# Rescheduling of the final combine (weight, multiply, add), the attention normalisation steps and the output-scatter issue in a fused mLSTM and MoE block

A Trainium2 kernel in raw Bass, reviewed for correctness before it was run.

## The reference

~~~python
import numpy as np
import jax
import jax.numpy as jnp
def _softmax(x, axis=-1):
    return jax.nn.softmax(x, axis=axis)
def _gelu(x):
    return jax.nn.gelu(x, approximate=True)
def _silu(x):
    return jax.nn.silu(x)
def _sigmoid(x):
    return jax.nn.sigmoid(x)
def _layernorm(x, axis=-1, eps=1e-05):
    m = jnp.mean(x, axis=axis, keepdims=True)
    v = jnp.var(x, axis=axis, keepdims=True)
    return (x - m) / jnp.sqrt(v + eps)
def _scatter_add(tgt, idx, src, axis=0):
    return tgt.at[idx].add(src)
def _segment_sum(src, seg, n):
    return jax.ops.segment_sum(src, seg, n)
kernel_name = 'mk_recurrent_d1_jaxref_r8_2b962f'
def setup_inputs(seed: int=0):
    np.random.seed(seed)
    _w = jnp.asarray
    def _L0_attn_setup():
        import jax, jax.numpy as jnp
        import numpy as np
        import math
        EPS = 1e-08
        B, S, D = (2, 256, 128)
        NH = 4
        DH = D // NH
        BLK = 4
        NQKV = D // BLK
        def _headwise(x, w):
            b, s, _ = x.shape
            xr = x.reshape(b, s, NQKV, BLK)
            y = jnp.einsum('bshi,hoi->bsho', xr, w)
            return y.reshape(b, s, -1)
        def _parallel_stabilized(q, k, v, ig, fg, eps=EPS):
            b, nh, s, dh = q.shape
            log_fg = jax.nn.log_sigmoid(fg)
            cs = jnp.concatenate([jnp.zeros((b, nh, 1, 1), q.dtype), jnp.cumsum(log_fg, axis=-2)], axis=-2)
            diff = cs - jnp.swapaxes(cs, -2, -1)
            ltr = jnp.tril(jnp.ones((s, s), dtype=bool))
            log_fg_mat = jnp.where(ltr[None, None], diff[:, :, 1:, 1:], -jnp.inf)
            log_D = log_fg_mat + jnp.swapaxes(ig, -2, -1)
            max_log_D = jnp.max(log_D, axis=-1, keepdims=True)
            D_mat = jnp.exp(log_D - max_log_D)
            qk = jnp.einsum('bnsd,bntd->bnst', q, k / math.sqrt(dh))
            C = qk * D_mat
            sum_C_abs = jnp.abs(jnp.sum(C, axis=-1, keepdims=True))
            normaliser = jnp.maximum(sum_C_abs, jnp.exp(-max_log_D))
            C_norm = C / (normaliser + eps)
            return jnp.einsum('bnst,bntd->bnsd', C_norm, v)
        def _multihead_layernorm(h, ln_w, eps=1e-05):
            mean = jnp.mean(h, axis=-1, keepdims=True)
            var = jnp.var(h, axis=-1, keepdims=True)
            hn = (h - mean) / jnp.sqrt(var + eps)
            gamma = (1.0 + ln_w).reshape(NH, DH)
            return hn * gamma[None, :, None, :]
        key = jax.random.key(seed)
        ks = jax.random.split(key, 8)
        std = math.sqrt(2.0 / (5.0 * BLK))
        x = jax.random.normal(ks[0], (B, S, D), dtype=jnp.float32)
        wq = jax.random.normal(ks[1], (NQKV, BLK, BLK), dtype=jnp.float32) * std
        wk = jax.random.normal(ks[2], (NQKV, BLK, BLK), dtype=jnp.float32) * std
        wv = jax.random.normal(ks[3], (NQKV, BLK, BLK), dtype=jnp.float32) * std
        gstd = math.sqrt(2.0 / (5.0 * 3 * D))
        wi = jax.random.normal(ks[4], (NH, 3 * D), dtype=jnp.float32) * gstd
        bi = jax.random.normal(ks[5], (NH,), dtype=jnp.float32)
        wf = jax.random.normal(ks[6], (NH, 3 * D), dtype=jnp.float32) * gstd
        bf = jnp.linspace(3.4, 6.0, NH, dtype=jnp.float32)
        ln_w = jnp.zeros((D,), dtype=jnp.float32)
        return {'x': x, 'wq': wq, 'wk': wk, 'wv': wv, 'wi': wi, 'bi': bi, 'wf': wf, 'bf': bf, 'ln_w': ln_w}
    _L0_attn_in = _L0_attn_setup()
    def _L0_ffn_setup():
        import jax, jax.numpy as jnp
        import numpy as np
        DIM = 128
        HIDDEN = 512
        E = 8
        B, S = (2, 512)
        key = jax.random.key(seed)
        ks = jax.random.split(key, 8)
        sd = 1.0 / np.sqrt(DIM)
        sh = 1.0 / np.sqrt(HIDDEN)
        return {'x': jax.random.normal(ks[0], (B, S, DIM), dtype=jnp.float32), 'router_w': jax.random.uniform(ks[1], (DIM, E), jnp.float32, -sd, sd), 'router_b': jax.random.uniform(ks[2], (E,), jnp.float32, -sd, sd), 'w1': jax.random.uniform(ks[3], (E, DIM, 2 * HIDDEN), jnp.float32, -sd, sd), 'b1': jax.random.uniform(ks[4], (E, 2 * HIDDEN), jnp.float32, -sd, sd), 'w2': jax.random.uniform(ks[5], (E, HIDDEN, DIM), jnp.float32, -sh, sh), 'b2': jax.random.uniform(ks[6], (E, DIM), jnp.float32, -sh, sh)}
    _L0_ffn_in = _L0_ffn_setup()
    _d = {'L0_attn_x': _L0_attn_in['x'], 'L0_attn_wq': _L0_attn_in['wq'], 'L0_attn_wk': _L0_attn_in['wk'], 'L0_attn_wv': _L0_attn_in['wv'], 'L0_attn_wi': _L0_attn_in['wi'], 'L0_attn_bi': _L0_attn_in['bi'], 'L0_attn_wf': _L0_attn_in['wf'], 'L0_attn_bf': _L0_attn_in['bf'], 'L0_attn_ln_w': _L0_attn_in['ln_w'], 'L0_ffn_router_w': _L0_ffn_in['router_w'], 'L0_ffn_router_b': _L0_ffn_in['router_b'], 'L0_ffn_w1': _L0_ffn_in['w1'], 'L0_ffn_b1': _L0_ffn_in['b1'], 'L0_ffn_w2': _L0_ffn_in['w2'], 'L0_ffn_b2': _L0_ffn_in['b2']}
    _x0 = _d['L0_attn_x']
    _d['L0_attn_x'] = jax.random.normal(jax.random.fold_in(jax.random.key(seed), 1), (16, 256, 128), dtype=_x0.dtype)
    del _x0
    return _d
def reference(L0_attn_x, L0_attn_wq, L0_attn_wk, L0_attn_wv, L0_attn_wi, L0_attn_bi, L0_attn_wf, L0_attn_bf, L0_attn_ln_w, L0_ffn_router_w, L0_ffn_router_b, L0_ffn_w1, L0_ffn_b1, L0_ffn_w2, L0_ffn_b2):
    def _L0_attn_ref(x, wq, wk, wv, wi, bi, wf, bf, ln_w):
        import jax, jax.numpy as jnp
        import numpy as np
        import math
        EPS = 1e-08
        B, S, D = (2, 256, 128)
        NH = 4
        DH = D // NH
        BLK = 4
        NQKV = D // BLK
        def _headwise(x, w):
            b, s, _ = x.shape
            xr = x.reshape(b, s, NQKV, BLK)
            y = jnp.einsum('bshi,hoi->bsho', xr, w)
            return y.reshape(b, s, -1)
        def _parallel_stabilized(q, k, v, ig, fg, eps=EPS):
            b, nh, s, dh = q.shape
            log_fg = jax.nn.log_sigmoid(fg)
            cs = jnp.concatenate([jnp.zeros((b, nh, 1, 1), q.dtype), jnp.cumsum(log_fg, axis=-2)], axis=-2)
            diff = cs - jnp.swapaxes(cs, -2, -1)
            ltr = jnp.tril(jnp.ones((s, s), dtype=bool))
            log_fg_mat = jnp.where(ltr[None, None], diff[:, :, 1:, 1:], -jnp.inf)
            log_D = log_fg_mat + jnp.swapaxes(ig, -2, -1)
            max_log_D = jnp.max(log_D, axis=-1, keepdims=True)
            D_mat = jnp.exp(log_D - max_log_D)
            qk = jnp.einsum('bnsd,bntd->bnst', q, k / math.sqrt(dh))
            C = qk * D_mat
            sum_C_abs = jnp.abs(jnp.sum(C, axis=-1, keepdims=True))
            normaliser = jnp.maximum(sum_C_abs, jnp.exp(-max_log_D))
            C_norm = C / (normaliser + eps)
            return jnp.einsum('bnst,bntd->bnsd', C_norm, v)
        def _multihead_layernorm(h, ln_w, eps=1e-05):
            mean = jnp.mean(h, axis=-1, keepdims=True)
            var = jnp.var(h, axis=-1, keepdims=True)
            hn = (h - mean) / jnp.sqrt(var + eps)
            gamma = (1.0 + ln_w).reshape(NH, DH)
            return hn * gamma[None, :, None, :]
        b, s, d = x.shape
        q = _headwise(x, wq).reshape(b, s, NH, DH).transpose(0, 2, 1, 3)
        k = _headwise(x, wk).reshape(b, s, NH, DH).transpose(0, 2, 1, 3)
        v = _headwise(x, wv).reshape(b, s, NH, DH).transpose(0, 2, 1, 3)
        gate_in = jnp.concatenate([x, x, x], axis=-1)
        ig = (gate_in @ wi.T + bi).transpose(0, 2, 1)[..., None]
        fg = (gate_in @ wf.T + bf).transpose(0, 2, 1)[..., None]
        h_tilde = _parallel_stabilized(q, k, v, ig, fg)
        h = _multihead_layernorm(h_tilde, ln_w)
        return h.transpose(0, 2, 1, 3).reshape(b, s, d)
    def _L0_ffn_ref(x, router_w, router_b, w1, b1, w2, b2):
        import jax, jax.numpy as jnp
        import numpy as np
        DIM = 128
        HIDDEN = 512
        E = 8
        B, S = (2, 512)
        logits = jnp.einsum('bsd,de->bse', x, router_w) + router_b
        probs = jax.nn.softmax(logits, axis=-1)
        top1 = jnp.argmax(probs, axis=-1)
        out = jnp.zeros_like(x)
        for i in range(E):
            h = jnp.einsum('bsd,df->bsf', x, w1[i]) + b1[i]
            a, g = jnp.split(h, 2, axis=-1)
            y = jnp.einsum('bsh,hd->bsd', a * jax.nn.sigmoid(g), w2[i]) + b2[i]
            out = out + jnp.where((top1 == i)[..., None], y, 0.0)
        return out
    x = L0_attn_x
    xn = _layernorm(x, axis=-1)
    s = _L0_attn_ref(xn, L0_attn_wq, L0_attn_wk, L0_attn_wv, L0_attn_wi, L0_attn_bi, L0_attn_wf, L0_attn_bf, L0_attn_ln_w)
    g = _silu(_L0_ffn_ref(xn, L0_ffn_router_w, L0_ffn_router_b, L0_ffn_w1, L0_ffn_b1, L0_ffn_w2, L0_ffn_b2))
    x = x + s * g
    return x
_drawn_inputs = setup_inputs
def setup_inputs(seed=0):
    import zlib
    import numpy as np
    out = dict(_drawn_inputs(seed))
    spreads = {'L0_attn_ln_w': (0.0, 0.8)}
    factors = {'L0_attn_bi': 8.0,
     'L0_attn_wf': 8.0,
     'L0_attn_bf': 2.699,
     'L0_ffn_b1': 6.952,
     'L0_ffn_b2': 4.356}
    for name, (base, spread) in spreads.items():
        noise = np.random.default_rng([zlib.crc32(name.encode()), seed]).standard_normal(out[name].shape)
        drawn = base * np.exp(spread * noise) if base else spread * noise
        out[name] = jnp.asarray(drawn.astype(out[name].dtype))
    for name, factor in factors.items():
        out[name] = (out[name] * factor).astype(out[name].dtype)
    return out
~~~

## The kernel before

This version passed the check below.

Parts that the change does not touch are left out, as marked.

~~~python
import itertools
from contextlib import ExitStack
import concourse.bass as bass
from concourse import mybir
F32 = mybir.dt.float32
F32R = mybir.dt.float32r
BF16 = mybir.dt.bfloat16
I32 = mybir.dt.int32
ALU = mybir.AluOpType
ACT = mybir.ActivationFunctionType
AX = mybir.AxisListType
P = 128
def mlstm_moe_block(nc, x, wq, wk, wv, wi, bi, wf, bf, ln_w, router_w, router_b, w1, b1, w2, b2, out):
    B, S, D = x.shape
    NTOK = B * S
    T = NTOK // P
    NH = bi.shape[0]
    DH = D // NH
    DA = DH + 1
    E = w1.shape[0]
    H2 = w1.shape[2]
    HID = H2 // 2
    HC = HID // P
    R = B * NH
    NBLK = T + E - 1
    NX = 4
    CH = 3
    DW = D + 1
    assert NBLK % CH == 0 and S == 2 * P and D == P and R == 64
    NCH = NBLK // CH
    XG = 8
    TG = T // XG
    NV = (T + 2) // 3
    DVE_VL = (3, 5, 7, 8, 10)
    GS = 8
    FORGET = 3
    PICK_BANK = (2, 3, 3, 4)
    PICK_COL = (0, 0, S, 0)
    NBS = B // 4
    NEG = -1.0e30
    GROUPS = [(0, 8), (8, 8)]
    NQ = 4
    SMALL_STEPS = NQ + 19
    NSTEPS = SMALL_STEPS + NQ
    SQUARES_AT = {6: (0, 1), 7: (2,), 9: (3,), 14: (4, 5), 15: (6,)}
    NORM_ATT = {7: 1, 8: 1, 9: 1, 10: 1, 11: 7, 12: 6, 13: 3, 14: 4, 15: 1}
    NORM_FFN = {0: (0, 0, 1), 1: (0, 1, 1), 2: (0, 1, 1), 3: (0, 1, 1), 4: (1, 2, 2), 5: (1, 2, 2), 6: (1, 2, 2), 7: (1, 2, 1),
                8: (0, 1, 1), 9: (0, 1, 1)}
    LOADS_S = {8: (0, 1, 2, 3), 9: (4, 5, 6), 10: (7, 8, 9), 11: (10, 11), 12: (12,)}
    NSLOT = 10
    NSS = 4
    COMBINE_AT = [max(18 + c, CH * c + 5) for c in range(NCH - 1)]
    SCAT_AT = [t * 14 // T for t in range(T)]
    GT = T // 2
    QT = GT // NQ
    EPS_LN = 1e-5
    EPS_N = 1e-8
    NL = E + 2 * NH
    VL = D + NL
    BIG = 3.0e38
    xs_dram = nc.dram_tensor("xs_sorted", (NBLK * P, DW), F32).ap()
    ss_dram = nc.dram_tensor("s_sorted", (NBLK * P, 2 * D), F32).ap()
    nrow_dram = nc.dram_tensor("negated_rows", (E, H2), F32).ap()
    x_t = x.rearrange("b (k p) d -> p (b k) d", p=P)
    out_rows = out.rearrange("b s d -> (b s) d")
    ctx = ExitStack()
    with ctx:
        def sb(name, shape, dt=F32):
            return ctx.enter_context(nc.sbuf_tensor(name, shape, dt))
        def sem(name):
            return ctx.enter_context(nc.semaphore(name))
        qk = sb("qk", [P, 2 * NTOK])
        xnT = qk[:, 0:NTOK]
        x_sb = qk[:, NTOK:2 * NTOK].rearrange("p (t d) -> p t d", t=T)
        sx = qk[:, :].rearrange("p (t n d) -> p t n d", t=T, n=2)
        def slot(q):
            return QT * (q // 2) + (T // 2) * (q % 2)
        def srows(q):
            return sx[:, slot(q):slot(q) + QT, 0, :].rearrange("p t (h d) -> p t h d", h=NH)
        xw = sb("xw", [P, T, DW])
        xn = xw[:, :, 0:D]
        yall = xw[:, :, :].rearrange("p t d -> p (t d)")[:, 0:NSLOT * CH * D].rearrange("p (i n d) -> p i n d", i=NSLOT, n=CH)
        u_all = sb("u_all", [P, T, NH, DA])
        w1_sb = sb("w1_sb", [P, E, H2])
        wc = sb("wc", [P, 3, H2])
        xsT = sb("xsT", [P, 2, D])
        w2_sb = sb("w2_sb", [P, E * HC * D])
        xs_sb = sb("xs_sb", [P, NX, CH, DW])
        ident = sb("ident", [P, P])
        ident_bf = sb("ident_bf", [P, P], BF16)
        tril = sb("tril", [P, P], BF16)
        ones_bf = sb("ones_bf", [P, P], BF16)
        zeros = sb("zeros", [P, S])
        block4 = sb("block4", [P, P])
        center = sb("center", [P, NH, DH])
        spread = sb("spread", [P, NH, DA])
        triones = sb("triones", [P, S])
        maskn = sb("maskn", [P, NH, P], BF16)
        desc8 = sb("desc8", [P, E])
        blk_start = sb("blk_start", [P, NBLK])
        nat = sb("nat", [P, 3, 4])
        wqk = sb("wqk", [P, P])
        wvl = sb("wvl", [P, VL])
        rb_sb = sb("rb_sb", [P, NL])
        gamma = sb("gamma", [P, D])
        b2_sb = sb("b2_sb", [P, E, D])
        b2_flat = b2_sb[:, :, :].rearrange("p e d -> p (e d)")
        stats = sb("stats", [P, T, 6])
        mv = sb("mv", [P, T, 2])
        NR = 64
# ... lines 111 to 152 left out
        cflat = cm[:, :, :, :, :].rearrange("p i h m s -> p (i h m s)")
        ss = cflat.rearrange("p (i n k d) -> p i n k d", i=NSS, n=CH, k=2)
        lgt = cflat[:, 0:T * NL].rearrange("p (t c) -> p t c", c=NL)
        gtok = cflat[:, 512:1152].rearrange("p (n k r) -> p n k r", n=5, r=R)
# ... lines 157 to 174 left out
        head_bank = ctx.enter_context(nc.psum_tensor("head_bank", [P, NH, 512], F32))
        bank = [ctx.enter_context(nc.psum_tensor(f"bank{i}", [P, 512], F32)) for i in (0, 1, 6, 7)]
        bank[2:2] = [head_bank[:, h, :] for h in range(NH)]
        xT_bank = [bank[i] for i in (0, 1, 6, 7)]
        NQA = 6
# ... lines 180 to 222 left out
        s_ye = sem("s_ye")
        s_ssl = [sem(f"s_ssl{c}") for c in range(NCH)]
        s_ost = [sem(f"s_ost{i}") for i in range(NCH - NSLOT + 1)]
        s_ss = sem("s_ss")
        s_ssf = sem("s_ssf")
# ... lines 228 to 287 left out
        NSMALL = 7
# ... lines 289 to 292 left out
        def _(sp):
# ... lines 294 to 316 left out
            def load_s(c):
                if c >= NSS:
                    sp.wait_ge(s_cb, c - NSS + 1)
                sp.dma_start(ss[:, c % NSS, :, :, :].rearrange("p n k d -> p n (k d)"),
                             ss_dram[c * CH * P:(c + 1) * CH * P, :].rearrange("(n p) d -> p n d", p=P)).then_inc(s_ssl[c], 16)
            def load_x(q, done):
                sp.dma_start(sx[:, slot(q):slot(q) + QT, 1, :], x_t[:, q * QT:(q + 1) * QT, :]).then_inc(done, 16)
# ... lines 324 to 329 left out
            sp.wait_ge(s_scat, 16 * T)
            for c in range(NCH):
                if c >= NX:
                    sp.wait_ge(s_xsp, (c - NX + 1) * CH)
                    sp.wait_ge(s_idx, c - NX + 1)
                sp.dma_start(xs_sb[:, c % NX, :, :],
                             xs_dram[c * CH * P:(c + 1) * CH * P, :].rearrange("(n p) d -> p n d", p=P)).then_inc(s_xs[c % NX], 16)
                if c == NX - 1:
                    sp.wait_ge(s_sc, B)
                    for q in range(6, 8):
                        load_x(q, s_xr[2])
                if c == 8:
                    sp.wait_ge(s_ss, 16 * T)
                    sp.wait_ge(s_ut, B)
                for i in LOADS_S.get(c, ()):
                    load_s(i)
            for i in range(NCH - NSLOT + 1):
                sp.wait_ge(s_ost[i], 16 * CH * (1 if i < NCH - NSLOT else NSLOT))
        @block.gpsimd
        def _(pool):
# ... lines 350 to 381 left out
                pool.wait_ge(s_rsq, g + 1)
                for t in (GS * g + 3, GS * g + 6, GS * g + 7):
                    pool.tensor_scalar(xn[:, t, :], x_sb[:, t, :], rstd[:, t:t + 1], nmr[:, t:t + 1],
                                       ALU.mult, ALU.add).then_inc(s_xnp, 1)
            normalised(0)
            pool.wait_ge(s_pz, 2)
            for x in range(2):
                for n in range(3):
                    q0 = 12 * x + 4 * n
                    cells = pick[:, :, n, :].rearrange("p j (i q) -> p j i q", q=32)[:, :, :, q0:q0 + NH]
                    pool.tensor_copy(cells, ident[:, R * x:R * (x + 1)].rearrange("p (h j i) -> p j i h", h=NH, i=4)).then_inc(s_pick, 1)
            pool.memset(u_all[:, :, :, DH - 1:DH], 1.0).then_inc(s_uones, 1)
            pool.memset(triones[:, :], 1.0).then_inc(s_tri, 1)
            pool.memset(maskn[:, :, :], 0.0).then_inc(s_maskc, 1)
            pool.memset(tril[:, :], 1.0).then_inc(s_cnt0, 1)
            pool.memset(ones_bf[:, :], 1.0).then_inc(s_cnt0, 1)
            normalised(1)
            pool.wait_ge(s_tri, 1)
            pool.affine_select(out=triones[:, 0:P], in_=triones[:, 0:P], compare_op=ALU.is_ge, fill=0.0,
                               base=0, pattern=[[1, P]], channel_multiplier=-1).then_inc(s_tri, 1)
            pool.wait_ge(s_cnt0, 2)
            pool.affine_select(out=tril[:, :], in_=tril[:, :], compare_op=ALU.is_ge, fill=0.0,
                               base=-1, pattern=[[1, P]], channel_multiplier=-1).then_inc(s_cnt0, 1)
            pool.iota(desc8[:, :], [[-1, E]], base=E, channel_multiplier=0,
                      allow_small_or_imprecise_dtypes=True).then_inc(s_cnt0, 1)
            pool.iota(blk_start[:, :], [[P, NBLK]], base=0, channel_multiplier=0,
                      allow_small_or_imprecise_dtypes=True).then_inc(s_cnt0, 1)
            pool.iota(blk_pos[:, :], [[P, NBLK]], base=0, channel_multiplier=1,
                      allow_small_or_imprecise_dtypes=True).then_inc(s_cnt0, 1)
            normalised(2)
            pool.wait_ge(s_maskc, 1)
            pool.affine_select(out=maskn[:, :, :], in_=maskn[:, :, :], compare_op=ALU.is_ge, fill=NEG,
                               base=0, pattern=[[0, NH], [1, P]], channel_multiplier=-1).then_inc(s_maskc, 1)
            pool.tensor_copy(ident_bf[:, :], ident[:, :]).then_inc(s_maskc, 1)
            normalised(3)
            pool.memset(xsT[:, :, :], 1.0).then_inc(s_xone, 1)
            pool.wait_ge(s_small, 16 * 4)
            pool.tensor_scalar(gamma[:, :], gamma[:, :], 1.0, None, ALU.add).then_inc(s_gamma, 1)
            pool.wait_ge(s_nr, 16)
            pool.wait_ge(s_w1, 16 * E)
            for e in range(E):
                pool.dma_start(w1_sb[0:P - 1, e, :], nrow_dram[e:e + 1, :].partition_broadcast(P - 1),
                               accum_op=ALU.add).then_inc(s_sub, 16)
            pool.wait_ge(s_id, 1)
            pool.wait_ge(s_fill, 32)
            pool.wait_ge(s_pos, 1)
            for t in range(T):
                if SCAT_AT[t] != (SCAT_AT[t - 1] if t else 0):
                    pool.wait_ge(s_sc, SCAT_AT[t])
                pool.indirect_dma_start(xs_dram, bass.IndirectOffsetOnAxis(ap=pos[:, t:t + 1], axis=0),
                                        xw[:, t, :], None).then_inc(s_scat, 16)
            pool.wait_ge(s_ssf, 16)
            for t in range(T):
                q = t // QT
                pool.wait_ge(s_xr[(0, 0, 0, 0, 1, 1, 2, 2)[q]], (64, 64, 64, 64, 32, 32, 32, 32)[q])
                pool.wait_ge(s_norm, NSTEPS * (q // NQ) + SMALL_STEPS + q % NQ + 1)
                pool.indirect_dma_start(ss_dram, bass.IndirectOffsetOnAxis(ap=pos[:, t:t + 1], axis=0),
                                        sx[:, slot(q) + t % QT, :, :].rearrange("p n d -> p (n d)"), None).then_inc(s_ss, 16)
            for c in range(NCH):
                for n in range(CH):
                    j = CH * c + n
                    if c < NCH - 1:
                        pool.wait_ge(s_cb, c + 1)
                    else:
                        pool.wait_ge(s_cb, NCH + n)
                    pool.wait_ge(s_idx, c + 1)
                    pool.indirect_dma_start(out_rows, bass.IndirectOffsetOnAxis(ap=idx[:, j:j + 1], axis=0),
                                            yall[:, c % NSLOT, n, :], None, bounds_check=NTOK - 1, oob_is_err=False).then_inc(s_ost[min(c, NCH - NSLOT)], 16)
        @block.scalar
        def _(act):
            act.dma_start(nat[:, 2, :], wv.rearrange("h o i -> (h o) i")).then_inc(s_wsmall, 16)
            act.dma_start(gates_raw[0:NH, :], wf).then_inc(s_wsmall, 16)
            act.dma_start(gates_raw[NH:2 * NH, :], wi).then_inc(s_wsmall, 16)
            act.dma_start(wvl[:, D:D + E], router_w).then_inc(s_wsmall, 16)
            act.dma_start(nat[:, 0, :], wq.rearrange("h o i -> (h o) i")).then_inc(s_wsmall, 16)
            act.dma_start(nat[:, 1, :], wk.rearrange("h o i -> (h o) i")).then_inc(s_wsmall, 16)
            def rsqrt_start(g):
                gt = slice(GS * g, GS * (g + 1))
                act.wait_ge(s_var, g + 1)
                act.activation(ra[:, gt], veps[:, gt], ACT.Sqrt).then_inc(s_y0, 1)
            def normalised(g):
                act.wait_ge(s_rsq, g + 1)
                for t in (GS * g + 1, GS * g + 2, GS * g + 5):
                    act.activation(xn[:, t, :], x_sb[:, t, :], ACT.Identity, scale=rstd[:, t:t + 1],
                                   bias=nmr[:, t:t + 1]).then_inc(s_xna, 1)
            def xT_copy(q):
                act.wait_ge(s_xT, q + 1)
                act.activation(xnT[:, q * 512:(q + 1) * 512], xT_bank[q % 4][:, :], ACT.Copy).then_inc(s_xTe, 1)
            def evac_vl(c):
                n = min(3, T - 3 * c)
                act.wait_ge(s_vl, c + 1)
                src = bank[2 + c % 4][:, 0:n * VL].rearrange("p (t c) -> p t c", c=VL)
                act.activation(lgt[:, 3 * c:3 * c + n, :], src[:, :, D:VL], ACT.Copy)
                act.activation(u_all[:, 3 * c:3 * c + n, :, 0:DH - 1],
                               src[:, :, 0:D].rearrange("p t (h d) -> p t h d", h=NH)[:, :, :, 0:DH - 1], ACT.Copy).then_inc(s_vla, 1)
            act.preload_act_table_set("sqrt_and_others")
            rsqrt_start(0)
            normalised(0)
            for n, v in ((0, router_b), (E, bf), (E + NH, bi)):
                act.dma_start(rb_sb[:, n:n + v.shape[0]], v.partition_broadcast(P)).then_inc(s_small, 16)
            act.dma_start(gamma[:, :], ln_w.partition_broadcast(P)).then_inc(s_small, 16)
            act.wait_ge(s_wT, 1)
            act.activation(wvl[:, 0:D], bank[4][:, P:2 * P], ACT.Copy).then_inc(s_wts, 1)
            act.activation(wvl[:, D + E:VL], bank[4][:, 2 * P:2 * P + 2 * NH], ACT.Copy).then_inc(s_wts, 1)
            act.activation(wqk[:, :], bank[4][:, 0:P], ACT.Copy, scale=float(DH) ** -0.5).then_inc(s_wts, 1)
            rsqrt_start(1)
            xT_copy(0)
            xT_copy(1)
            normalised(1)
            evac_vl(0)
            act.wait_ge(s_lr, 16)
            act.activation(last_rows, last_rows, ACT.Copy, scale=-1.0).then_inc(s_neg, 1)
            rsqrt_start(2)
            xT_copy(2)
            xT_copy(3)
            evac_vl(1)
            normalised(2)
            evac_vl(2)
# ... lines 500 to 561 left out
                act.activation(wc[:, j % 3, HID:H2], w1_sb[:, bass.ds(e, 1), HID:H2], ACT.Copy).then_inc(s_wc, 1)
            def evac_xs(j):
                act.wait_ge(s_xsp, j + 1)
                if j >= 2:
                    act.wait_ge(s_h, j - 1)
                act.activation(xsT[0:P - 1, j % 2, :], bank[4 if j else 0][0:P - 1, 0:P], ACT.Copy).then_inc(s_xse, 1)
            def gate(j):
                act.wait_ge(s_hg, j + 1)
                if j >= 2:
                    act.wait_ge(s_uu, j - 1)
                act.activation(sg[:, j % 2, :, :].rearrange("p c t -> p (c t)"), bank[2 * (j % 2) + 1][:, :],
                               ACT.Tanh, scale=0.5).then_inc(s_th, 1)
            def squares(q):
                act.wait_ge(s_sc, 4 * (q // 2 + 1))
                act.wait_ge(s_oe, 2 * (q + 1))
                act.activation(srows(q), u_all[:, q * QT:(q + 1) * QT, :, 0:DH], ACT.Square).then_inc(s_sq, 1)
            for b in range(2):
                for m in range(3):
                    decay(b, m)
                left_rows(2 + b)
            for b in range(B):
                if b == B - 1:
                    act.wait_ge(s_cm, 2 * (B - 1))
                    gate(0)
                evac_u(b)
                if b + 2 < B:
                    for m in range(3):
                        decay(b + 2, m)
                if b == 1:
                    forget_row()
                if b == B - 2:
                    act.wait_ge(s_xone, 1)
                    evac_xs(0)
                    act.preload_act_table_set("silu_and_others")
                for q in SQUARES_AT.get(b, ()):
                    squares(q)
                if b % 4 < 2 and b // 4 + 1 < NBS:
                    act.wait_ge(s_sel, 2)
                    act.wait_ge(s_seld, 1)
                    right_rows(b // 4 + 1, 2 * (b % 4))
                    right_rows(b // 4 + 1, 2 * (b % 4) + 1)
                if b + 4 < B:
                    left_rows(b + 4)
                if b == B - 4:
                    act.wait_ge(s_sub, 16 * E)
                    act.wait_ge(s_b1, 16)
                    act.wait_ge(s_bexp, 1)
                    copy_w(0)
                if b == B - 3:
                    copy_w(1)
            def silu(j):
                c, n = j // CH, j % CH
                act.wait_ge(s_yb, j + 1)
                if c >= NSLOT and n == 0:
                    act.wait_ge(s_ost[c - NSLOT], 16 * CH)
                act.activation(yall[:, c % NSLOT, n, :], yb[:, j % 2, :], ACT.Silu).then_inc(s_ye, 1)
            act.wait_ge(s_scat, 16 * T)
            for j in range(NBLK + 2):
                if j + 1 < NBLK:
                    evac_xs(j + 1)
                if j == 1:
                    squares(7)
                if 1 <= j < NBLK - 1:
                    copy_w(j + 1)
                if 1 <= j < NBLK:
                    gate(j)
                if j >= 2:
                    silu(j - 2)
        @block.vector
        def _(dve):
            chain = [0]
            def link(ins, fill=None):
                chain[0] += 1
                ins.then_inc(s_chain, 1)
                if fill:
                    nxt = next(fill, None)
                    if nxt is not None:
                        chain[0] += 1
                        nxt.then_inc(s_chain, 1)
                dve.wait_ge(s_chain, chain[0])
            def rsqrt_steps(v, n):
                a, b, y, y2 = ra[:, 0:n], rb_[:, 0:n], ry[:, 0:n], ry2[:, 0:n]
                yield dve.tensor_scalar(a.bitcast(I32), v.bitcast(I32), 1, None, ALU.logical_shift_right)
                yield dve.tensor_scalar(y.bitcast(I32), a.bitcast(I32), -1.0, float(0x5F3759DF), ALU.mult, ALU.add)
                for _ in range(3):
                    yield dve.tensor_tensor(a, y, y, ALU.mult)
                    yield dve.scalar_tensor_tensor(b, a, -0.5, v, ALU.mult, ALU.mult)
                    yield dve.scalar_tensor_tensor(y2, b, 1.5, y, ALU.add, ALU.mult)
                    y, y2 = y2, y
                return y
            def stats_of(g, t0, t1):
                for t in range(GS * g + t0, GS * g + t1):
                    if t % TG == 0:
                        dve.wait_ge(s_x[t // TG], 16)
                    last = dve.bn_stats(stats[:, t, :], x_sb[:, t, :])
                return last
            def variance(g):
                gt = slice(GS * g, GS * (g + 1))
                for t in range(GS * g, GS * (g + 1)):
                    last = dve.bn_aggr(mv[:, t, :], stats[:, t, :])
                link(last)
                dve.tensor_scalar(veps[:, gt], mv[:, gt, 1], EPS_LN, None, ALU.add).then_inc(s_var, 1)
            def newton(g):
                gt = slice(GS * g, GS * (g + 1))
                dve.wait_ge(s_var, g + 1)
                dve.wait_ge(s_y0, g + 1)
                link(dve.reciprocal(ry[:, gt], ra[:, gt]))
                link(dve.tensor_tensor(rb_[:, gt], ry[:, gt], ry[:, gt], ALU.mult))
                link(dve.scalar_tensor_tensor(ry2[:, gt], rb_[:, gt], -0.5, veps[:, gt], ALU.mult, ALU.mult))
                link(dve.scalar_tensor_tensor(rstd[:, gt], ry2[:, gt], 1.5, ry[:, gt], ALU.add, ALU.mult))
                dve.scalar_tensor_tensor(nmr[:, gt], mv[:, gt, 0], -1.0, rstd[:, gt], ALU.mult, ALU.mult).then_inc(s_rsq, 1)
                dve.wait_ge(s_rsq, g + 1)
            def normalised(g):
                for t in (GS * g, GS * g + 4):
                    dve.tensor_scalar(xn[:, t, :], x_sb[:, t, :], rstd[:, t:t + 1], nmr[:, t:t + 1],
                                      ALU.mult, ALU.add).then_inc(s_xn, 1)
            def evac_vl(c):
                n = min(3, T - 3 * c)
                dve.wait_ge(s_vl, c + 1)
                src = bank[2 + c % 4][:, 0:n * VL].rearrange("p (t c) -> p t c", c=VL)
                dve.tensor_copy(lgt[:, 3 * c:3 * c + n, :], src[:, :, D:VL])
                dve.tensor_copy(u_all[:, 3 * c:3 * c + n, :, 0:DH - 1],
                                src[:, :, 0:D].rearrange("p t (h d) -> p t h d", h=NH)[:, :, :, 0:DH - 1]).then_inc(s_vld, 1)
            dve.memset(b2_sb[:, :, :], 0.0).then_inc(s_pz, 1)
            dve.memset(dflat[:, 1536:2304], 0.0).then_inc(s_pz, 1)
            dve.memset(ohc[:, 0:1], 0.0).then_inc(s_pz, 1)
# ... lines 688 to 718 left out
            def route():
                yield dve.tensor_tensor(lg[:, :, :], lgt[:, :, 0:E], rb_sb[:, 0:E].unsqueeze(1).to_broadcast([P, T, E]), ALU.add)
                yield dve.tensor_reduce(rmax[:, :], lg[:, :, :], AX.X, ALU.max)
                yield dve.tensor_tensor(r1[:, :, :], lg[:, :, :], rmax[:, :].unsqueeze(2).to_broadcast([P, T, E]), ALU.is_equal)
                yield dve.tensor_tensor(lg[:, :, :], r1[:, :, :], desc8[:, :].unsqueeze(1).to_broadcast([P, T, E]), ALU.mult)
                yield dve.tensor_reduce(rmax[:, :], lg[:, :, :], AX.X, ALU.max)
            dve.wait_ge(s_cnt0, 6)
            router = route()
# ... lines 727 to 738 left out
            dve.wait_ge(s_gg, 1)
            dve.tensor_tensor_scan(mm, bank[2][R:P, 0:S], zeros[R:P, :], -BIG, ALU.max, ALU.add).then_inc(s_mm, 1)
            dve.wait_ge(s_mm, 1)
            dve.tensor_scalar(ns[:, 0, :], mm, -1.0, None, ALU.mult).then_inc(s_ns, 1)
# ... lines 743 to 822 left out
            def attention():
                blocks = experts_of_blocks()
                places = positions()
                for b in range(B):
# ... lines 827 to 834 left out
                    if 2 <= b < 11:
                        step_of = next(blocks, None)
                        if step_of is not None:
                            link(step_of)
                    step(normals, NORM_ATT.get(b, 0))
                    if b == B - 4:
                        dve.wait_ge(s_sub, 16 * E)
# ... lines 842 to 847 left out
            def normalise(g):
                b0, nb = GROUPS[g]
                nt = 2 * nb
                n = nt * NH
                uv = u_all[:, 2 * b0:2 * b0 + nt, :, 0:DH]
                rs = u_all[:, 2 * b0:2 * b0 + nt, :, DH]
                quarters = [(i * nt // NQ, (i + 1) * nt // NQ) for i in range(NQ)]
                for i, (a, b) in enumerate(quarters):
                    dve.wait_ge(s_sq, NQ * g + i + 1)
                    yield dve.tensor_reduce(ssum[:, a * NH:b * NH], srows(NQ * g + i), AX.X, ALU.add)
                dve.wait_ge(s_tm, 1)
                dve.wait_ge(s_oe, b0 + nb)
                yield dve.scalar_tensor_tensor(den[:, 0:n].rearrange("p (t h) -> p t h", h=NH), rs, -1.0, rs, ALU.mult, ALU.max)
                d4 = den[:, 0:n].rearrange("p (b k h) -> p b k h", k=2, h=NH)
                yield dve.tensor_tensor(d4, d4, tm[:, :, :].rearrange("p k (h b) -> p b k h", h=NH)[:, b0:b0 + nb, :, :], ALU.max)
                yield dve.tensor_scalar(den[:, 0:n], den[:, 0:n], EPS_N, None, ALU.add)
                yield dve.reciprocal(rden[:, 0:n], den[:, 0:n])
                yield dve.scalar_tensor_tensor(ssum[:, 0:n], ssum[:, 0:n], 1.0 / DH, rden[:, 0:n], ALU.mult, ALU.mult)
                yield dve.tensor_tensor(ssum[:, 0:n], ssum[:, 0:n], rden[:, 0:n], ALU.mult)
                yield dve.tensor_scalar(veps[:, 0:n], ssum[:, 0:n], EPS_LN, None, ALU.add)
                y = yield from rsqrt_steps(veps[:, 0:n], n)
                yield dve.tensor_tensor(coef[:, 0:n], y, rden[:, 0:n], ALU.mult)
                for i, (a, b) in enumerate(quarters):
                    yield dve.tensor_tensor(srows(NQ * g + i), uv[:, a:b, :, :],
                                            coef[:, a * NH:b * NH].rearrange("p (t h) -> p t h", h=NH).unsqueeze(3).to_broadcast([P, b - a, NH, DH]),
                                            ALU.mult)
            def normalise_all(groups):
                for g in groups:
                    yield from normalise(g)
            def step(steps, count=1):
                for _ in range(count):
                    dve.wait_ge(s_norm, norms[0])
                    ins = next(steps, None)
                    if ins is None:
                        return False
                    norms[0] += 1
                    ins.then_inc(s_norm, 1)
                return True
            norms = [0]
            def product(j):
                dve.wait_ge(s_th, j + 1)
                dve.wait_ge(s_h, j + 1)
                if j >= 2:
                    dve.wait_ge(s_yp, j - 1)
                flat = "p c t -> p (c t)"
                dve.scalar_tensor_tensor(uT[:, j % 2, :, :].rearrange(flat), sg[:, j % 2, :, :].rearrange(flat), 1.0,
                                         bank[2 * (j % 2)][:, :], ALU.add, ALU.mult).then_inc(s_uu, 1)
            def add_bias(j):
                e = dve.value_load(bexp_i[0:1, j:j + 1], min_val=0, max_val=E - 1)
                dve.wait_ge(s_yp, j + 1)
                if j >= 2:
                    dve.wait_ge(s_ye, j - 1)
                dve.scalar_tensor_tensor(yb[:, j % 2, :], bank[6 + j % 2][:, 0:D], 0.5, b2_flat[:, bass.ds(e * D, D)],
                                         ALU.mult, ALU.add).then_inc(s_yb, 1)
            def weighted(c):
                dve.wait_ge(s_gamma, 1)
                dve.wait_ge(s_ssl[c], 16)
                rows = ss[:, c % NSS, :, 0, :]
                dve.tensor_tensor(rows, rows, gamma[:, :].unsqueeze(1).to_broadcast([P, CH, D]), ALU.mult).then_inc(s_gm, 1)
            def combine(c, n0, n1):
                y = yall[:, c % NSLOT, n0:n1, :]
                dve.wait_ge(s_ye, CH * c + n1)
                dve.wait_ge(s_gm, c + 1)
                dve.tensor_tensor(y, y, ss[:, c % NSS, n0:n1, 0, :], ALU.mult).then_inc(s_mix, 1)
                mixed[0] += 1
                dve.wait_ge(s_mix, mixed[0])
                dve.tensor_tensor(y, y, ss[:, c % NSS, n0:n1, 1, :], ALU.add).then_inc(s_cb, 1)
            mixed = [0]
            def token_index(c):
                dve.wait_ge(s_xs[c % NX], 16 * (c // NX + 1))
                dve.tensor_tensor(idx[:, CH * c:CH * (c + 1)], xs_sb[:, c % NX, :, D].bitcast(I32), past_i[:, CH * c:CH * (c + 1)],
                                  ALU.bitwise_or).then_inc(s_idx, 1)
            normals = normalise_all(range(len(GROUPS)))
            attention()
            dve.wait_ge(s_w2, 32)
            dve.wait_ge(s_scat, 16 * T)
            for j in range(NBLK + 2):
                at = NORM_FFN.get(j, (0, 0, 0))
                if 1 <= j < NBLK - 1:
                    copy_w(j + 1)
                step(normals, at[0])
                if 1 <= j < NBLK:
                    product(j)
                step(normals, at[1])
                if j % CH == 1 and j < NBLK:
                    token_index(j // CH)
                if 1 <= j <= NBLK:
                    add_bias(j - 1)
                if j in COMBINE_AT:
                    weighted(COMBINE_AT.index(j))
                    combine(COMBINE_AT.index(j), 0, CH)
                if j == NBLK - 1:
                    weighted(NCH - 1)
                if j >= NBLK - 1:
                    combine(NCH - 1, j - NBLK + 1, j - NBLK + 2)
                step(normals, at[2])
            assert next(normals, None) is None
        @block.tensor
        def _(pe):
            def keep_warm(n, b):
                for _ in range(n):
                    pe.matmul(bank[b][:, 0:S], zeros[:, 0:P], zeros[:, :], start=True, stop=True)
            def transposes(q):
                if q >= 4:
                    pe.wait_ge(s_xTe, q - 3)
                if q in (2, 4):
                    keep_warm(1, (0, 1, 6, 7)[q % 4])
                pe.wait_ge(s_xn, q + 1)
                pe.wait_ge(s_xna, 3 * (q // 2) + (3 if q % 2 else 2))
                pe.wait_ge(s_xnp, 3 * (q // 2) + (3 if q % 2 else 1))
                for i in range(4):
                    last = pe.transpose(xT_bank[q % 4][:, i * P:(i + 1) * P], xn[:, 4 * q + i, :], ident[:, :])
                last.then_inc(s_xT, 1)
            def vl_free(c):
                if c in DVE_VL:
                    pe.wait_ge(s_vld, DVE_VL.index(c) + 1)
                else:
                    pe.wait_ge(s_vla, c - len([i for i in DVE_VL if i < c]) + 1)
            def values(q):
                pe.wait_ge(s_xTe, q + 1)
                for t in range(4 * q, 4 * q + 4):
                    c = t // 3
                    if t % 3 == 0 and c >= 4:
                        vl_free(c - 4)
                    last = pe.matmul(bank[2 + c % 4][:, t % 3 * VL:(t % 3 + 1) * VL], xnT[:, t * P:(t + 1) * P], wvl[:, :],
                                     start=True, stop=True)
                    if t % 3 == 2 or t == T - 1:
                        last.then_inc(s_vl, 1)
            pe.wait_ge(s_zero, 1)
            keep_warm(12, 7)
            pe.wait_ge(s_wsmall, 16 * 6)
            pe.wait_ge(s_const, 9)
            pe.wait_ge(s_nat, 3)
            pe.matmul(bank[4][:, 0:P], natbd[:, 0, :], natbd[:, 1, :], start=True, stop=True)
            pe.matmul(bank[4][:, P:2 * P], natbd[:, 2, :], center[:, :, :].rearrange("p h d -> p (h d)"), start=True, stop=True)
            for n in range(3):
                last = pe.matmul(bank[4][:, 2 * P:2 * P + 2 * NH], gates_raw[:, n * D:(n + 1) * D], ident[0:2 * NH, 0:2 * NH],
                                 start=(n == 0), stop=(n == 2))
            last.then_inc(s_wT, 1)
            keep_warm(2, 7)
            transposes(0)
            transposes(1)
            pe.wait_ge(s_wts, 3)
            for q in range(2, T // 4):
                values(q - 2)
                transposes(q)
            values(T // 4 - 2)
            values(T // 4 - 1)
            def queries(c):
                if c >= 4:
                    pe.wait_ge(s_qe, c - 3)
                else:
                    pe.wait_ge(s_xTe, T // 4)
# ... lines 1001 to 1034 left out
            def rowsT(j):
                if j % CH == 0:
                    pe.wait_ge(s_xs[j // CH % NX], 16 * (j // CH // NX + 1))
                if j >= 1:
                    pe.wait_ge(s_xse, j)
                pe.transpose(bank[4 if j else 0][:, 0:P], xs_sb[:, j // CH % NX, j % CH, 0:D], ident[:, :]).then_inc(s_xsp, 1)
            def log_decay(b, m):
                n = 3 * b + m
# ... lines 1043 to 1158 left out
            for j in range(1, NBLK + 1):
# ... lines 1160 to 1167 left out
                if j >= 1:
                    down(j - 1, pe.value_load(bexp_i[0:1, j - 1:j], min_val=0, max_val=E - 1))
            for n in range(CH):
                pe.wait_ge(s_cb, NCH + n)
                keep_warm(2, n)
_INS = ["L0_attn_x", "L0_attn_wq", "L0_attn_wk", "L0_attn_wv", "L0_attn_wi", "L0_attn_bi", "L0_attn_wf", "L0_attn_bf",
        "L0_attn_ln_w", "L0_ffn_router_w", "L0_ffn_router_b", "L0_ffn_w1", "L0_ffn_b1", "L0_ffn_w2", "L0_ffn_b2"]
def kernel(**inputs):
# ... lines 1176 to 1181 left out
    for name in _INS:
        a = _np.ascontiguousarray(inputs[name])
        arrays[f"in_{name}"] = a
        args.append(nc.dram_tensor(f"in_{name}", a.shape, _mybir.dt.from_np(a.dtype), kind="ExternalInput").ap())
    shape = tuple(inputs["L0_attn_x"].shape)
    out = nc.dram_tensor("out_x", shape, _mybir.dt.float32, kind="ExternalOutput").ap()
# ... lines 1188 to 1191 left out
~~~

## The change

The change spreads the last stage of the kernel, `yall * ss + x`, more evenly over the FFN block loop. The old `combine` is split into `product_of` and `sum_of`, and the weighting of each chunk and the multiply and add of each chunk but the last get their own trip tables (`WEIGHT_AT`, `MULT_AT`, `ADD_AT`), from trip `J0` on. ScalarE runs `silu(j - 2)` first in its trip so that VectorE gets its input sooner. The normalisation steps and the loads of the sorted rows are redistributed to match, and GpSimd drains its queue before and at chosen points of the output scatter.

~~~diff
--- before.py
+++ after.py
@@ -41,16 +41,20 @@
     GROUPS = [(0, 8), (8, 8)]
     NQ = 4
     SMALL_STEPS = NQ + 19
     NSTEPS = SMALL_STEPS + NQ
-    SQUARES_AT = {6: (0, 1), 7: (2,), 9: (3,), 14: (4, 5), 15: (6,)}
-    NORM_ATT = {7: 1, 8: 1, 9: 1, 10: 1, 11: 7, 12: 6, 13: 3, 14: 4, 15: 1}
+    J0 = 20
+    RETIRE_AT = (4, 7, 10)
+    SQUARES_AT = {6: (0, 1), 7: (2,), 8: (3,), 14: (4, 5), 15: (6,)}
+    NORM_ATT = {7: 2, 8: 1, 9: 1, 10: 3, 11: 5, 12: 3, 13: 3, 14: 5, 15: 1}
     NORM_FFN = {0: (0, 0, 1), 1: (0, 1, 1), 2: (0, 1, 1), 3: (0, 1, 1), 4: (1, 2, 2), 5: (1, 2, 2), 6: (1, 2, 2), 7: (1, 2, 1),
                 8: (0, 1, 1), 9: (0, 1, 1)}
-    LOADS_S = {8: (0, 1, 2, 3), 9: (4, 5, 6), 10: (7, 8, 9), 11: (10, 11), 12: (12,)}
+    LOADS_S = {8: (0, 1, 2, 3), 9: (4, 5), 10: (6, 7), 11: (8, 9), 12: (10, 11, 12)}
     NSLOT = 10
     NSS = 4
-    COMBINE_AT = [max(18 + c, CH * c + 5) for c in range(NCH - 1)]
+    WEIGHT_AT = [J0 + 3 * c // 2 for c in range(NCH - 1)] + [NBLK - 3]
+    MULT_AT = [max(J0 + (3 * c + 1) // 2, CH * c + 4) for c in range(NCH - 1)]
+    ADD_AT = [max(J0 + (3 * c + 2) // 2, CH * c + 4) for c in range(NCH - 1)]
     SCAT_AT = [t * 14 // T for t in range(T)]
     GT = T // 2
     QT = GT // NQ
     EPS_LN = 1e-5
@@ -436,9 +440,12 @@
                 pool.wait_ge(s_xr[(0, 0, 0, 0, 1, 1, 2, 2)[q]], (64, 64, 64, 64, 32, 32, 32, 32)[q])
                 pool.wait_ge(s_norm, NSTEPS * (q // NQ) + SMALL_STEPS + q % NQ + 1)
                 pool.indirect_dma_start(ss_dram, bass.IndirectOffsetOnAxis(ap=pos[:, t:t + 1], axis=0),
                                         sx[:, slot(q) + t % QT, :, :].rearrange("p n d -> p (n d)"), None).then_inc(s_ss, 16)
+            pool.drain()
             for c in range(NCH):
+                if c in RETIRE_AT:
+                    pool.drain()
                 for n in range(CH):
                     j = CH * c + n
                     if c < NCH - 1:
                         pool.wait_ge(s_cb, c + 1)
@@ -616,18 +623,18 @@
                     act.wait_ge(s_ost[c - NSLOT], 16 * CH)
                 act.activation(yall[:, c % NSLOT, n, :], yb[:, j % 2, :], ACT.Silu).then_inc(s_ye, 1)
             act.wait_ge(s_scat, 16 * T)
             for j in range(NBLK + 2):
+                if j >= 2:
+                    silu(j - 2)
                 if j + 1 < NBLK:
                     evac_xs(j + 1)
                 if j == 1:
                     squares(7)
                 if 1 <= j < NBLK - 1:
                     copy_w(j + 1)
                 if 1 <= j < NBLK:
                     gate(j)
-                if j >= 2:
-                    silu(j - 2)
         @block.vector
         def _(dve):
             chain = [0]
             def link(ins, fill=None):
@@ -903,14 +910,16 @@
                 dve.wait_ge(s_gamma, 1)
                 dve.wait_ge(s_ssl[c], 16)
                 rows = ss[:, c % NSS, :, 0, :]
                 dve.tensor_tensor(rows, rows, gamma[:, :].unsqueeze(1).to_broadcast([P, CH, D]), ALU.mult).then_inc(s_gm, 1)
-            def combine(c, n0, n1):
+            def product_of(c, n0, n1):
                 y = yall[:, c % NSLOT, n0:n1, :]
                 dve.wait_ge(s_ye, CH * c + n1)
                 dve.wait_ge(s_gm, c + 1)
                 dve.tensor_tensor(y, y, ss[:, c % NSS, n0:n1, 0, :], ALU.mult).then_inc(s_mix, 1)
                 mixed[0] += 1
+            def sum_of(c, n0, n1):
+                y = yall[:, c % NSLOT, n0:n1, :]
                 dve.wait_ge(s_mix, mixed[0])
                 dve.tensor_tensor(y, y, ss[:, c % NSS, n0:n1, 1, :], ALU.add).then_inc(s_cb, 1)
             mixed = [0]
             def token_index(c):
@@ -925,22 +934,33 @@
                 at = NORM_FFN.get(j, (0, 0, 0))
                 if 1 <= j < NBLK - 1:
                     copy_w(j + 1)
                 step(normals, at[0])
+                if j in WEIGHT_AT:
+                    weighted(WEIGHT_AT.index(j))
+                if j == MULT_AT[NCH - 2]:
+                    product_of(NCH - 2, 0, CH)
+                    sum_of(NCH - 2, 0, CH)
+                if j == NBLK - 1:
+                    product_of(NCH - 1, 0, 1)
+                    sum_of(NCH - 1, 0, 1)
                 if 1 <= j < NBLK:
                     product(j)
                 step(normals, at[1])
                 if j % CH == 1 and j < NBLK:
                     token_index(j // CH)
                 if 1 <= j <= NBLK:
                     add_bias(j - 1)
-                if j in COMBINE_AT:
-                    weighted(COMBINE_AT.index(j))
-                    combine(COMBINE_AT.index(j), 0, CH)
-                if j == NBLK - 1:
-                    weighted(NCH - 1)
-                if j >= NBLK - 1:
-                    combine(NCH - 1, j - NBLK + 1, j - NBLK + 2)
+                if j >= NBLK:
+                    product_of(NCH - 1, j - NBLK + 1, j - NBLK + 2)
+                    sum_of(NCH - 1, j - NBLK + 1, j - NBLK + 2)
+                for c in range(NCH):
+                    if j < CH * c + 4 or c >= NCH - 2:
+                        continue
+                    if j == MULT_AT[c]:
+                        product_of(c, 0, CH)
+                    if j == ADD_AT[c]:
+                        sum_of(c, 0, CH)
                 step(normals, at[2])
             assert next(normals, None) is None
         @block.tensor
         def _(pe):
~~~

## The check

The check is the build for the chip, then a run in the instruction-level simulator with its race detector on. The run must end, and the outputs must be finite and agree with the reference within bounds. The ways it can end:

A. it passes
B. a data race: two accesses to the same memory (SBUF, PSUM or DRAM) that nothing orders, a PSUM bank conflict among them
C. a semaphore race: a wait that different increments can meet, or an increment or clear that is not ordered with a wait and can change what the wait sees
D. deadlock or hang: instructions wait on each other for ever, whether the build finds the cycle, the simulator stops, or the run times out
E. NaN or inf turns up in an output or on the way
F. wrong values: finite, but they differ from the reference by more than the check allows
G. a read of memory that was never written or still holds another tile's data, or an access out of bounds
H. the build refuses the kernel: no space, an operand or instruction that the hardware rules do not allow, or a check of the builder such as low-precision accumulation
I. the chip stops the program with an error

## The review, before the run

Sizes: T = 32, E = 8, NBLK = 39, CH = 3, NCH = 13, NSS = 4, NSLOT = 10.

**Trip tables (least trusted).** `WEIGHT_AT = [J0 + 3 * c // 2 for c in range(NCH - 1)] + [NBLK - 3]`.
- For c = 0..11 this gives 20, 21, 23, 24, 26, 27, 29, 30, 32, 33, 35, 36.
- The appended entry for chunk 12 is NBLK - 3 = 36, so 36 appears twice.
- The loop runs `if j in WEIGHT_AT: weighted(WEIGHT_AT.index(j))`. `index(36)` returns 11, and only one call is made per trip.
- `weighted(12)` is therefore never emitted. The old explicit `weighted(NCH - 1)` at `j == NBLK - 1` was removed, and the rest of the VectorE loop is visible and contains no other call.

`s_gm` gets one increment per `weighted`, 12 in all. At j = 38, `product_of(NCH - 1, 0, 1)` executes `dve.wait_ge(s_gm, c + 1)`, which is 13. Nothing can raise it, so VectorE stops there, before `product(38)` and `add_bias(37)`.

The other engines then stop:
- ScalarE waits in `silu(37)` for `s_yb` 38.
- PE waits for the last product.
- GpSimd waits for `s_cb` 13.
- SP waits for `s_ost[3]` at 480. Chunks 3 to 11 supply only 432.

**Could anything fail earlier?**
- MULT_AT is 20, 22, 23, 25, 26, 28, 29, 31, 32, 34, 35, 37. ADD_AT is 21, 22, 24, 25, 27, 28, 30, 31, 33, 34, 36, 37. Each add follows its own multiply, and chunks stay in order. `sum_of` waits for the latest `s_mix`, so the in-place update of `y` is ordered.
- Slots of `ss`: `load_s` waits `s_cb >= c - NSS + 1`, which comes after the last reader's add. Load 9 in SP trip 11 needs `s_cb` 6, reached at j = 28, well before the xs chunk 12 behind it is wanted around j = 35. Loads 10 to 12 need 7, 8 and 9, reached by j = 33.
- `silu(j - 2)` first: it needs `add_bias(j - 2)` from VectorE trip j - 1. That depends on `gate(j - 1)`, which ScalarE issued in its previous trip. No cycle. It touches only `yb` and `yall`, guarded by `s_yb`, `s_ye` and `s_ost`.
- Chunk 11 at j = 37 needs `s_ye` 36, that is `silu(35)`, whose bias add was at j = 36. Safe.
- Normalisation count: each group yields 27 steps, 54 in total. NORM_ATT now sums to 24 (it was 25) and NORM_FFN to 30, exactly 54. The closing `assert` holds.
- `squares(3)` moved from trip 8's successor to trip 8. It keeps its waits on `s_sc` 8 and `s_oe` 8. The reduction that reads it is the fourth step, at b = 9, giving the same lag as before. `squares(7)` still precedes the step that reads it, at j = 3.
- `yall` slot reuse: chunks 10 to 12 wait for output scatters 0 to 2, released from j = 21 onwards.
- `pool.drain()` adds no semaphore and sits in program order before waits that can be met. A small doubt remains about whether the build accepts it.
- Numerics: the multiply and add are the same operations as before, so no values change.

No earlier race or bad read was found. The program runs to trip 38 and stays there.

Chances: A 2%, B 2%, C 1%, D 92%, E 0.5%, F 1%, G 0.5%, H 1%, I 0%.

Forecast: D.

## The result

The version deadlocked.

~~~text
DeadlockException: Deadlock detected!
simulate(): machine quiescent with 9 timeline(s) still parked — deadlock:
  core 0 I-2126: parked on SemWait { wait: SyncWait { sync_type: semaphore, id: 110, ant_name: Some("s_yb"), wait_mode: sem_ge_imm, wait_value: Some(38), wait_reg: None }, receive_overhead_ns: 8 }
  core 0 I-2128: parked on DeviceAcquire { device: Engine { engine: Activation, component: WAIT_STAGE }, role: OTHER, parts: DeviceParts { mask: 65535, mode: 0 } }
  core 0 I-4243: parked on SemWait { wait: SyncWait { sync_type: semaphore, id: 176, ant_name: Some("s_gm"), wait_mode: sem_ge_imm, wait_value: Some(13), wait_reg: None }, receive_overhead_ns: 7 }
  core 0 I-4245: parked on DeviceAcquire { device: Engine { engine: DVE, component: WAIT_STAGE }, role: OTHER, parts: DeviceParts { mask: 65535, mode: 0 } }
  core 0 I-4248: parked on DeviceAcquire { device: Engine { engine: DVE, component: WAIT_STAGE }, role: OTHER, parts: DeviceParts { mask: 65535, mode: 0 } }
  core 0 I-690: parked on SemWait { wait: SyncWait { sync_type: semaphore, id: 177, ant_name: Some("s_cb"), wait_mode: sem_ge_imm, wait_value: Some(13), wait_reg: None }, receive_overhead_ns: 8 }
  core 0 I-7109: parked on SemWait { wait: SyncWait { sync_type: semaphore, id: 151, ant_name: Some("s_uu"), wait_mode: sem_ge_imm, wait_value: Some(39), wait_reg: None }, receive_overhead_ns: 12 }
  core 0 I-7147: parked on SemWait { wait: SyncWait { sync_type: semaphore, id: 170, ant_name: Some("s_ost3"), wait_mode: sem_ge_imm, wait_value: Some(480), wait_reg: None }, receive_overhead_ns: 0 }
  core 0 I-7149: parked on DeviceAcquire { device: Engine { engine: Activation, component: WAIT_STAGE }, role: OTHER, parts: DeviceParts { mask: 65535, mode: 0 } }
  Core 0: DVE is stuck at I-4243 (TensorTensor, kernel.py:918): s_gm (Sem176) is 12 and must be >= 13. Everything found on this core that adds to it has run; DVE I-4170 (TensorTensor, kernel.py:913) is the last in program order.
  Core 0: PE is stuck at I-7109 (EventSemaphore, just before kernel.py:1139): s_uu (Sem151) is 38 and must be >= 39. DVE I-4249 (TensorScalarPtr, kernel.py:900) would add 1, but comes 3 instructions after I-4243, where DVE is stuck.
  Core 0: SP is stuck at I-7147 (UnconditionalBranch, just after kernel.py:324): s_ost3 (Sem170) is 432 and must be >= 480. PL I-693 (DMACopy, kernel.py:455) would add 16, but comes 2 instructions after I-690, where PL is stuck; 2 more instructions would add to it.
[cut]
~~~

## The repair

A later version passed the same check. Against the failing version:

~~~diff
--- before.py
+++ after.py
@@ -45,19 +45,19 @@
     J0 = 20
     RETIRE_AT = (4, 7, 10)
     SQUARES_AT = {6: (0, 1), 7: (2,), 8: (3,), 14: (4, 5), 15: (6,)}
     NORM_ATT = {7: 2, 8: 1, 9: 1, 10: 3, 11: 5, 12: 3, 13: 3, 14: 5, 15: 1}
     NORM_FFN = {0: (0, 0, 1), 1: (0, 1, 1), 2: (0, 1, 1), 3: (0, 1, 1), 4: (1, 2, 2), 5: (1, 2, 2), 6: (1, 2, 2), 7: (1, 2, 1),
                 8: (0, 1, 1), 9: (0, 1, 1)}
     LOADS_S = {8: (0, 1, 2, 3), 9: (4, 5), 10: (6, 7), 11: (8, 9), 12: (10, 11, 12)}
     NSLOT = 10
     NSS = 4
-    WEIGHT_AT = [J0 + 3 * c // 2 for c in range(NCH - 1)] + [NBLK - 3]
+    WEIGHT_AT = [J0 + 3 * c // 2 for c in range(NCH - 1)] + [NBLK - 2]
     MULT_AT = [max(J0 + (3 * c + 1) // 2, CH * c + 4) for c in range(NCH - 1)]
     ADD_AT = [max(J0 + (3 * c + 2) // 2, CH * c + 4) for c in range(NCH - 1)]
     SCAT_AT = [t * 14 // T for t in range(T)]
     GT = T // 2
     QT = GT // NQ
     EPS_LN = 1e-5
     EPS_N = 1e-8
     NL = E + 2 * NH
     VL = D + NL
~~~

## Why

**Fault.** The table `WEIGHT_AT = [J0 + 3 * c // 2 for c in range(NCH - 1)] + [NBLK - 3]` contains one trip number twice. With J0 = 20, NCH = 13 and NBLK = 39, its first twelve entries are 20, 21, 23, 24, 26, 27, 29, 30, 32, 33, 35, 36. The entry for c = 11 is 20 + 33 // 2 = 36. The appended entry for chunk 12 is 39 - 3 = 36 as well.

The loop reads the table by value: `if j in WEIGHT_AT:` and then `weighted(WEIGHT_AT.index(j))`. `index` returns the first match, and each trip makes at most one call. Trip 36 therefore emits `weighted(11)`, and no trip emits `weighted(12)`. The change also removed the explicit `weighted(NCH - 1)` that the old code made at `j == NBLK - 1`.

**How the message comes about.** Each `weighted` adds one to `s_gm`, so it ends at 12. In trip 38, `product_of(NCH - 1, 0, 1)` executes `dve.wait_ge(s_gm, c + 1)`, which asks for 13. In the message this wait sits on I-4243, the multiply. The last instruction that adds to `s_gm`, I-4170, stands earlier on the same engine and has already run. No later instruction and no other engine holds the missing increment back: it was never emitted. The jam is thus a wait without a producer, not a cycle.

The other parked engines wait for things behind that point:

- PE wants `s_uu` 39, which `product(38)` adds. In trip 38 that call comes after the stuck multiply, and the tool places it three instructions later.
- ScalarE wants `s_yb` 38, which `add_bias(37)` adds, later still in the same trip.
- GpSimd wants `s_cb` 13. Chunks 0 to 11 give 12, and the thirteenth is the `sum_of` right after the stuck `product_of`.
- SP wants `s_ost[3]` at 16 * 3 * 10 = 480. Chunks 3 to 11 give 9 * 48 = 432. The last 48 come from the scatters of chunk 12, the first of which GpSimd is waiting to issue.

**Repair.** The shown hunk changes only the appended entry, to `[NBLK - 2]`, which is 37. That value is absent from the first twelve entries, so `index(37)` returns 12 and trip 37 emits `weighted(12)`. `s_gm` reaches 13 before trip 38 needs it.

Its own inputs arrive in time. Load 12 waits for `s_cb` 9, which the add of chunk 8 supplies in trip 33, and `weighted` waits for `s_ssl[12]`. This cures the fault: the missing multiply by `gamma` is now issued. The cure still depends on the table having no duplicates, because the lookup is unchanged.

The other parts of the change stay as they were in the version that passed: the two uses of `pool.drain()`, the early `silu(j - 2)`, the split of `combine`, and the new `NORM_ATT`, `SQUARES_AT` and `LOADS_S`. They did not cause the deadlock.

**Not settled.** No run shows whether the rescheduling makes the kernel faster. Looping over all c with `WEIGHT_AT[c] == j` would also emit both calls in trip 36; that form is not run.

## On a chip

The fault would also hang a chip: no instruction in the program raises `s_gm` to 13, so VectorE would wait for ever and the run would end in an execution timeout. This rests on the code and on the Trainium skill's "Debugging Trainium Hangs", which lists unsatisfiable semaphore waits as a cause of kernel hangs; it was not run on a chip.

## The review in hindsight

The review was right, and its first step decided it. It wrote out all thirteen entries of `WEIGHT_AT`, noticed that "36 appears twice", and read the lookup beside it: "`index(36)` returns 11, and only one call is made per trip." It then confirmed that the old call for the last chunk was gone and counted `s_gm` as 12 against a wait for 13.

The predicted stall point and the values for the other engines match the tool: `s_yb` 38, `s_cb` 13, and `s_ost[3]` at 432 of 480. For PE it said only that it waits for the last product, which the tool shows as `s_uu` 39.

The review left a small doubt about whether the build accepts `pool.drain()`. The simulation shows that it does.

## What to carry to other kernels

When a schedule becomes a table of trip numbers that is read with `in` and `index`, write the table out with the real sizes and look for a value that occurs twice: the second entry is dropped without any error. Be most careful with an entry appended by a different formula from the rest, and with an explicit last call that the change removes. Then count the increments actually emitted for each semaphore against its highest wait. An end check such as `assert next(normals, None) is None` catches leftover steps while the program is being built (a table that asks for too many passes it, since `step` then just returns `False`), but here it covered only the normalisation steps.
